# A change to a kernel

A Trainium2 kernel in raw Bass. Each change is traced through the code before it is run; then its result is given, and at the end why.

## The inputs

From the reference program:

~~~python
kernel_name = 'mk_seq_postln_d2_jaxref_r8_af72a7'
~~~

The reference program's inputs, by name, type and shape:

~~~text
L0_attn_x: float32 [2, 1024, 256]
L0_attn_Wq: float32 [256, 256]
L0_attn_bq: float32 [256]
L0_attn_Wk: float32 [256, 64]
L0_attn_bk: float32 [64]
L0_attn_Wv: float32 [256, 64]
L0_attn_bv: float32 [64]
L0_attn_Wo: float32 [256, 256]
L0_attn_bo: float32 [256]
L0_attn_alpha: float32 [16]
L0_ffn_weight: float32 [256, 256]
L0_ffn_bias: float32 [256]
L1_attn_Wq: float32 [256, 256]
L1_attn_bq: float32 [256]
L1_attn_Wk: float32 [256, 256]
L1_attn_bk: float32 [256]
L1_attn_Wv: float32 [256, 256]
L1_attn_bv: float32 [256]
L1_attn_Wo: float32 [256, 256]
L1_attn_bo: float32 [256]
L1_ffn_gate_w: float32 [8, 256]
L1_ffn_wg: float32 [8, 256, 128]
L1_ffn_wu: float32 [8, 256, 128]
L1_ffn_wd: float32 [8, 128, 256]
L1_ffn_sg: float32 [256, 256]
L1_ffn_su: float32 [256, 256]
L1_ffn_sd: float32 [256, 256]
~~~

## The kernel

This version passes the check below. Parts that the changes do not touch are left out, as marked.

~~~python
from contextlib import ExitStack
import numpy as np
import concourse.bass as bass
from concourse import mybir
F32 = mybir.dt.float32
BF16 = mybir.dt.bfloat16
I32 = mybir.dt.int32
U32 = mybir.dt.uint32
ACT = mybir.ActivationFunctionType
ALU = mybir.AluOpType
AX = mybir.AxisListType
P = 128
# ... lines 13 to 16 left out
CT = 4
# ... lines 18 to 22 left out
NG = HEADS // GH
NI = NB * NG
EXPERTS = 8
# ... lines 26 to 31 left out
FIRST = 3
BOUND = 40.0
class Count:
    def __init__(self, eng, sem, base=0):
        self.eng, self.sem, self.base, self.n = eng, sem, base, 0
    def inc(self, ins):
        ins.then_inc(self.sem, 1)
        self.n += 1
    def then(self, ins):
        self.inc(ins)
        self.eng.wait_ge(self.sem, FIRST + self.base + self.n)
def build(nc, a, out):
    ctx = ExitStack()
    with ctx:
        def sb(name, shape, dt=F32):
            return ctx.enter_context(nc.sbuf_tensor(name, shape, dt))
        def sem(name):
            return ctx.enter_context(nc.semaphore(name))
        ps = ctx.enter_context(nc.psum_tensor("ps", [P, 8, 512], F32))
        ident = sb("ident", [P, P])
# ... lines 52 to 56 left out
        shared_mem = sb("shared_mem", [P, 12288])
# ... lines 58 to 64 left out
        w1qkv = sb("w1qkv", [P, 2, 768])
# ... lines 66 to 73 left out
        small = sb("small", [P, 6, 80])
        lens = sb("lens", [P, CT * 2 * HEADS])
        blk = sb("blk", [P, 4, 32])
        gatew = sb("gatew", [P, 2, EXPERTS])
        iota8 = sb("iota8", [P, EXPERTS])
# ... lines 79 to 86 left out
        wd = heads_mem[:, 4096:6144].rearrange("p (e n) -> p e n", e=EXPERTS)
# ... lines 88 to 90 left out
        qT = shared_mem[:, 0:4096].bitcast(BF16).rearrange("p (b h n) -> p b h n", b=2, h=GH)
        kT = shared_mem[:, 4096:8192].bitcast(BF16).rearrange("p (b h n) -> p b h n", b=2, h=GH)
        qs = shared_mem[:, 8192:10240].bitcast(BF16).rearrange("p (t h n) -> p t h n", t=TPB, h=GH)
        ks = shared_mem[:, 10240:12288].bitcast(BF16).rearrange("p (t h n) -> p t h n", t=TPB, h=GH)
        xs = shared_mem[:, 0:1024].rearrange("p (t n) -> p t n", t=CT)
        xT = shared_mem[:, 1024:2048].rearrange("p (k n) -> p k n", k=2)
        qk = shared_mem[:, 2048:4096].rearrange("p (t n) -> p t n", t=CT)
        w_ffn = shared_mem[:, 4096:5120].rearrange("p (t n) -> p t n", t=CT)
        tmp1 = shared_mem[:, 5120:7168].rearrange("p (t n) -> p t n", t=CT)
        tmp2 = shared_mem[:, 7168:9216].rearrange("p (t n) -> p t n", t=CT)
        yst = shared_mem[:, 9216:10240].rearrange("p (g n) -> p g n", g=NG // 2)
        w_proj = shared_mem[:, 10240:11264].rearrange("p (t n) -> p t n", t=CT)
        aT = shared_mem[:, 11264:11776].bitcast(BF16).rearrange("p (k n) -> p k n", k=2)
        a4 = shared_mem[:, 11776:12288].bitcast(BF16).rearrange("p (t n) -> p t n", t=CT)
# ... lines 105 to 107 left out
        quant1 = shared_mem[:, 0:1024].rearrange("p (t n) -> p t n", t=CT)
        quant2 = shared_mem[:, 1024:2048].rearrange("p (t n) -> p t n", t=CT)
# ... lines 110 to 114 left out
        causal = probs_mem[:, 0:1024]
        masked = probs_mem[:, 1024:2048]
        rowmax = probs_mem[:, 4096:4160].rearrange("p (m n) -> p m n", m=2)
        hT = probs_mem[:, 0:5120].rearrange("p (e n) -> p e n", e=NE)
# ... lines 119 to 130 stand in the diff
        block = ctx.enter_context(nc.Block())
        programs = {e: [] for e in ("sync", "gpsimd", "scalar", "vector", "tensor")}
        names = ("sync", "gpsimd", "scalar", "vector", "tensor")
        starts = []
        def loop_sem(name, by=FIRST):
            s = sem(name)
            starts.append((s, by))
            return s
        def alone(eng):
            eng.sem_inc(s_alone, 1)
# ... lines 141 to 155 left out
        loads = {
            "x0": [(xres[:, 0:CT, :], x_in[:, 0:CT, :]), (ident[:, :], a["ident"])],
            "w4": [(w4raw, a["w4"].rearrange("(k p) n -> p k n", p=P)), (identb[:, :], a["identb"])],
            "qkv": [(w0qkv, a["w0qkv"].rearrange("(k p) n -> p k n", p=P)),
                    (b_qkv[0][:, :], a["b_qkv0"].to_broadcast([P, 384])),
                    (alpha[:, :], a["alpha"].to_broadcast([P, HEADS])),
                    (rope[:, :, :, :], a["rope"])],
            "x": [(xres[:, CT:NT, :], x_in[:, CT:NT, :])],
            "late": [(wo[:, :, :], a["wo0"].rearrange("g p n -> p g n")),
                     (w1qkv[:, :, :], a["w1qkv"].rearrange("(k p) n -> p k n", p=P)),
                     (b_qkv[1][:, :], a["b_qkv1"].to_broadcast([P, 768])),
                     (b_o[0][:, :], a["bo0"].to_broadcast([P, C])),
                     (b_o[1][:, :], a["bo1"].to_broadcast([P, C])),
                     (b_ffn[:, :], a["b4"].to_broadcast([P, C])),
# ... lines 170 to 172 left out
        s_load = {group: sem(f"s_load_{group}") for group in loads}
# ... lines 174 to 189 left out
        class Norm:
            def __init__(self, dve, c, s, w, slot, slots=1):
                self.dve, self.k, self.c, self.w, self.slot = dve, Count(dve, s, c * NORM_COUNT), c, w, slot
                self.slots = slice(slot, slot + slots)
            def sum(self, banks, summed, c=None, w=None):
                c, w = self.c if c is None else c, self.w if w is None else w
                nc.vector.tensor_tensor(w, ps[:, banks:banks + 2, :].rearrange("p k (t n) -> p (k t) n", n=C),
                                        xres[:, bass.ds(c * CT, CT), :], ALU.add).then_inc(summed, 1)
# ... lines 198 to 229 left out
        def mxfp4(k, x, o, rows, buffers):
# ... lines 231 to 239 left out
            def wide(s):
                return s.rearrange("p (t b o) -> p t b o", t=rows, o=1).to_broadcast([P, rows, C // 32, 32])
# ... lines 242 to 262 left out
        def y_of(c, odd):
            first = (c // 2) * 2 * NG + c % 2 if isinstance(c, int) else 2 * NG + (c - 2)
# ... lines 265 to 268 left out
        def x_of(c):
            return xres[:, bass.ds(c * CT, CT), :]
        def add_bias(m, layer, s_xb):
            nc.gpsimd.tensor_tensor(x_of(m), x_of(m), b_o[layer][:, None, :].to_broadcast([P, CT, C]),
                                    ALU.add).then_inc(s_xb, 1)
        def stage_y(pool, m, layer, s_proj, s_yst, s_xb):
            pool.wait_ge(s_proj, FIRST + m)
            alone(pool)
            nc.gpsimd.tensor_tensor(yst, y_of(m, 0), y_of(m, 1), ALU.add).then_inc(s_yst, 1)
# ... lines 278 to 285 left out
        class FirstChunk:
            def __init__(self, layer):
                self.layer = layer
                self.s_yst, self.s_xb = loop_sem(f"s_yst{layer}"), loop_sem(f"s_xb{layer}")
                self.s_proj, self.s_summed = loop_sem(f"s_proj{layer}"), loop_sem(f"s_summed{layer}")
                self.s_norm, self.s_scale = loop_sem(f"s_norm{layer}"), loop_sem(f"s_scale{layer}")
                self.s_dve_norm = loop_sem(f"s_dve_norm{layer}")
                self.s_a4, self.s_dve_quant = loop_sem(f"s_a4{layer}"), loop_sem(f"s_dve_quant{layer}")
                self.s_half_y, self.s_half = sem(f"s_half_y{layer}"), sem(f"s_half{layer}")
                self.s_half_sum = sem(f"s_half_sum{layer}")
            def stage(self, g, m):
                dst = (first_yst, yst)[m]
                nc.gpsimd.tensor_tensor(dst[:, g, :], y_of(m, 0)[:, g, :], y_of(m, 1)[:, g, :], ALU.add
                                        ).then_inc(self.s_half_y, 1)
            def project(self, pe, half):
# ... lines 301 to 303 left out
                for t in range(2):
                    for g in range(NG // 2):
                        last = nc.tensor.matmul(ps[:, 7, t * C:(t + 1) * C],
# ... lines 307 to 309 left out
            def sum(self, dve):
                dve.wait_ge(self.s_xb, FIRST + 1)
                for half in range(2):
                    dve.wait_ge(self.s_half, half + 1)
                    nc.vector.tensor_tensor(first_w[:, 2 * half:2 * half + 2, :],
                                            ps[:, 7, :].rearrange("p (t n) -> p t n", n=C),
                                            xres[:, 2 * half:2 * half + 2, :], ALU.add).then_inc(self.s_half_sum, 1)
            def norm(self, dve):
                dve.wait_ge(self.s_half_sum, 2)
                dve.sem_inc(self.s_proj, 1)
                dve.sem_inc(self.s_summed, 1)
                norm = Norm(dve, 0, self.s_dve_norm, first_w, 1)
                norm.stats()
                dve.sem_inc(self.s_scale, 1)
                norm.apply(x_of(0)).then_inc(self.s_norm, 1)
            def quantise(self, dve, m):
                k = Count(dve, self.s_dve_quant, m * QUANT_COUNT)
# ... lines 327 to 332 stand in the diff
                self.kh = KEYS_OF[layer]
                self.nqk = (320, 512)[layer]
                self.nh = self.nqk // HD
                self.count = (17, 2)[layer]
                self.s_xs = loop_sem(f"s_xs{layer}")
                self.s_xt_ps = loop_sem(f"s_xt_ps{layer}")
                self.s_xT = loop_sem(f"s_xT{layer}")
                self.s_qkv_ps = loop_sem(f"s_qkv_ps{layer}")
                self.s_raw = loop_sem(f"s_raw{layer}")
                self.s_vals = loop_sem(f"s_vals{layer}")
                self.s_biased = loop_sem(f"s_biased{layer}")
                self.s_squares = loop_sem(f"s_squares{layer}")
                self.s_cos = loop_sem(f"s_cos{layer}")
                self.s_sin = loop_sem(f"s_sin{layer}")
                self.s_dve = loop_sem(f"s_proj_dve{layer}")
                self.s_heads = loop_sem(f"s_heads{layer}")
            def turn_x(self, pe, m):
                pe.wait_ge(self.s_xs, FIRST + m + 1)
                if self.layer == 1:
                    pe.wait_ge(self.s_raw, FIRST + m)
                pe.wait_ge(self.s_xT, FIRST + m)
                for t in range(CT):
                    for kk in range(2):
                        last = nc.tensor.transpose(ps[:, 6 + kk, t * P:(t + 1) * P],
                                                   xs[:, t, kk * P:(kk + 1) * P], ident[:, :])
                last.then_inc(self.s_xt_ps, 1)
            def products(self, pe, m):
                pe.wait_ge(self.s_xT, FIRST + m + 1)
                pe.wait_ge(self.s_biased, FIRST + m)
                w = w0qkv if self.layer == 0 else w1qkv[:, :, :]
                for t in range(CT):
                    for o, i, n in (((ps[:, 2 + t, 0:384], 0, 384),) if self.layer == 0 else
                                    ((ps[:, 2 + t, :], 0, 512),
                                     (ps[:, 6 + t // 2, (t % 2) * 256:(t % 2) * 256 + 256], 512, 256))):
                        for kk in range(2):
                            last = nc.tensor.matmul(o, xT[:, kk, t * P:(t + 1) * P], w[:, kk, i:i + n],
                                                    start=kk == 0, stop=kk == 1)
                last.then_inc(self.s_qkv_ps, 1)
            def keep_xT(self, act, m):
                act.wait_ge(self.s_xt_ps, FIRST + m + 1)
                act.wait_ge(self.s_qkv_ps, FIRST + m)
                nc.scalar.copy(xT, ps[:, 6:8, :]).then_inc(self.s_xT, 1)
# ... lines 375 to 378 left out
            def keep_values(self, act, m):
                act.wait_ge(self.s_qkv_ps, FIRST + m + 1)
                act.wait_ge(self.s_vals, FIRST + m)
                nc.scalar.copy(values_raw.rearrange("p (b t) n -> p b t n", b=2),
                               ps[:, 6:8, :].rearrange("p b (t n) -> p b t n", t=2)).then_inc(self.s_raw, 1)
# ... lines 384 to 401 left out
            def bias(self, dve, m, b, t0):
# ... lines 403 to 406 left out
                vec.tensor_tensor(qk[:, :, 0:self.nqk], ps[:, 2:6, 0:self.nqk],
                                  b_qkv[self.layer][:, None, 0:self.nqk].to_broadcast([P, CT, self.nqk]),
                                  ALU.add).then_inc(self.s_biased, 1)
# ... lines 410 to 443 left out
            def finish(self, dve, m, b, t0):
# ... lines 445 to 468 left out
        def head():
            p = Projection(0)
            s_w4 = loop_sem("s_w4")
            s_w4q, s_w4t = sem("s_w4q"), sem("s_w4t")
            @on("scalar")
            def _(act):
                loaded(act, "x0")
                nc.scalar.copy(xs, xres[:, 0:CT, :]).then_inc(p.s_xs, 1)
                p.keep_xT(act, 0)
                loaded(act, "x")
                with act.Fori(1, NC) as m:
                    act.wait_ge(p.s_xt_ps, FIRST + m)
                    nc.scalar.copy(xs, x_of(m)).then_inc(p.s_xs, 1)
# ... lines 482 to 485 left out
            def _(pe):
# ... lines 487 to 492 left out
                pt = ps[:, 0, 0:256].bitcast(BF16)
                for kk in range(2):
                    for r in range(2):
                        last = nc.tensor.transpose(pt[:, kk * C + r * P:kk * C + (r + 1) * P],
                                                   a4[:, r, kk * P:(kk + 1) * P], identb[:, :])
                last.then_inc(s_w4t, 1)
                with pe.Fori(1, NC) as m:
                    p.turn_x(pe, m)
# ... lines 501 to 512 left out
            def _(dve):
                loaded(dve, "w4")
                k = Count(dve, s_w4)
                mxfp4(k, w4raw, a4[:, 0:2, :], 2, (tmp1, tmp2)).then_inc(s_w4q, 1)
                dve.wait_ge(s_w4t, 1)
                nc.vector.tensor_copy(wq4[:, :, :], ps[:, 0, 0:256].bitcast(BF16).rearrange("p (k n) -> p k n", k=2))
                loaded(dve, "qkv")
                with dve.Fori(0, NB) as b:
                    for h in range(2):
# ... lines 522 to 525 left out
                        p.finish(dve, m, b, h * CT)
            barrier()
        STEPS = [(c, kt) for c in range(2) for kt in range(4 * c + 4)]
        NS = len(STEPS)
# ... lines 530 to 535 stand in the diff
        class Operands:
            def __init__(self, layer, tag):
                self.kh = KEYS_OF[layer]
                self.units = [("q", n) for n in range(GH)] + [("k", n) for n in range(self.kh)]
                self.s_split = loop_sem(f"s_split{tag}{layer}")
                self.s_dve = loop_sem(f"s_split_dve{tag}{layer}")
                self.s_turned = loop_sem(f"s_turned{tag}{layer}")
                self.s_operand = loop_sem(f"s_operand{tag}{layer}")
            def split(self, dve, i, kinds="qk", count=None):
                count = i if count is None else count
                vec = nc.vector
                for kind in kinds:
                    k = Count(dve, self.s_dve, count * 2 * SPLIT + SPLIT * (kind == "k"))
# ... lines 549 to 561 left out
                    k.then(vec.tensor_tensor(rest, s3, slot(slots[0][0]), ALU.subtract))
                    k.then(vec.tensor_copy(slot(slots[1][0]), rest))
                    vec.tensor_copy(slot(slots[1][1]), slot(slots[1][0]))
                    last = vec.tensor_tensor(slot(slots[2][0]), rest, slot(slots[1][0]), ALU.subtract)
                    last.then_inc(self.s_split, 1)
                    dve.wait_ge(self.s_split, FIRST + 2 * count + (1 if kind == "q" else 2))
                    assert k.n == SPLIT
# ... lines 569 to 593 left out
        def maxima(layer, scores_ops):
            kh = KEYS_OF[layer]
            ops = Operands(layer, "_max")
            s_ones = sem(f"s_max_ones{layer}")
            s_zero = sem(f"s_max_zero{layer}")
            s_no_shift = sem(f"s_no_shift{layer}")
            s_strip = sem(f"s_strip{layer}")
            s_longest = sem(f"s_longest{layer}")
            s_over = sem(f"s_over{layer}")
            s_guard = sem(f"s_guard{layer}")
            s_flag = sem(f"s_flag{layer}")
            s_row = loop_sem(f"s_row{layer}")
            s_read = loop_sem(f"s_row_read{layer}")
            s_dve = loop_sem(f"s_max_dve{layer}")
# ... lines 608 to 620 left out
            def fill(dve):
                vec = nc.vector
                dve.wait_ge(s_strip, 1)
                with dve.Fori(0, NI) as i:
# ... lines 625 to 628 left out
                    for n in range(NR):
# ... lines 630 to 633 left out
                        vec.tensor_tensor(masked[:, 0:w], rows, causal[:, T - w:T], ALU.add).then_inc(s_read, 1)
# ... lines 635 to 646 left out
            def _(dve):
# ... lines 648 to 655 left out
                if layer == 0:
                    vec.tensor_reduce(guard[:, 0:1], alpha[:, :], AX.X, ALU.max,
# ... lines 658 to 660 left out
                    scores_ops.split(dve, 0)
                else:
                    dve.wait_ge(s_no_shift, 1)
                    scores_ops.split(dve, 0)
                    dve.wait_ge(s_over, 1)
                    vec.tensor_tensor(guard[:, 0:1], guard[:, 2:3], guard[:, 3:4], ALU.mult).then_inc(s_guard, 1)
# ... lines 667 to 674 left out
            def _(pe):
                pe.wait_ge(s_flag, 1)
                large = pe.value_load(flag[0:1, 0:1], min_val=0, max_val=1)
                with pe.If(large > 0):
                    with pe.Fori(0, NI) as i:
                        for n in range(len(ops.units)):
                            ops.turn(pe, i, None, n)
                        pe.wait_ge(ops.s_operand, FIRST + len(ops.units) * (i + 1))
                        for n in range(NR):
# ... lines 684 to 686 left out
                            for half in range((w + 511) // 512):
                                last = nc.tensor.matmul(ps[:, 2 * (n % 2) + half, 0:min(512, w - 512 * half)],
                                                        qT[:, 0, h, t * P:(t + 1) * P],
                                                        kT[:, 0, h if kh == GH else 0,
                                                           512 * half:min(512 * half + 512, w)],
# ... lines 692 to 698 stand in the diff
            s_exp = loop_sem(f"s_exp{layer}")
            s_mask = loop_sem(f"s_mask{layer}")
            s_av = loop_sem(f"s_av{layer}")
# ... lines 702 to 706 left out
            NU = len(ops.units)
# ... lines 708 to 720 left out
            def take(dve, i, c):
                dve.wait_ge(s_out_ps, FIRST + 2 * i + c + 1)
                nc.vector.tensor_copy(raw, ps[:, 6, :]).then_inc(s_taken, 1)
            def normalise(dve, i, buf, c):
                dve.wait_ge(s_taken, FIRST + 2 * i + c + 1)
                k = Count(dve, s_den, 6 * i + 3 * c)
                k.then(nc.vector.transpose(den[:, :], raw))
                sums = den[:, :].rearrange("p (j r) -> p j r", r=32)[:, :, HD * (1 - buf):HD * (1 - buf) + 1]
                k.then(nc.vector.reciprocal(rsum[:, buf, :, buf:buf + 1], sums))
                k.then(nc.vector.transpose(den[:, :].rearrange("p (j a r) -> p j a r", a=2, r=HD),
                                           rsum[:, buf, :, :, None].to_broadcast([P, CH // 32, 2, HD])))
                nc.vector.tensor_tensor(yT[:, i, c * CH:(c + 1) * CH], raw, den[:, :],
                                        ALU.mult).then_inc(s_y, 1)
                dve.wait_ge(s_y, FIRST + 2 * i + c + 1)
            @on("vector")
            def _(dve):
                vec = nc.vector
                ops.copy_first(dve, vec.tensor_copy, 0)
                values(dve, 0, 0)
                dve.wait_ge(ops.s_turned, FIRST + NU)
                ops.split(dve, 1)
                def body(i, buf, more):
                    last_but_one = isinstance(i, int) and i == NI - 2
                    if more:
                        if last_but_one:
                            first.sum(dve)
                        take(dve, i, 0)
                        for n in range(NU):
                            ops.operand(dve, i + 1, 1 - buf, n)
# ... lines 750 to 752 left out
                        if last_but_one and layer == 0:
                            first.norm(dve)
                    else:
                        take(dve, i, 0)
# ... lines 757 to 762 stand in the diff
                        ops.split(dve, i + 2, "q")
                    take(dve, i, 1)
# ... lines 765 to 770 stand in the diff
            @on("tensor")
            def _(pe):
                ops.turn_first(pe)
                def scores(i, buf, s):
                    c, kt = STEPS[s]
                    lo = P * max(kt - 4 * c, 0)
                    for pair in range(2):
                        n = 2 * s + pair
                        pe.wait_ge(s_exp, FIRST + i * 2 * NS + n - 2)
                        for h in (2 * pair, 2 * pair + 1):
                            last = nc.tensor.matmul(ps[:, 2 * (n % 3) + h % 2, 0:CH - lo],
# ... lines 782 to 785 left out
                def values_product(i, buf, s):
# ... lines 787 to 789 left out
                    if s in DIAG:
                        pe.wait_ge(s_mask, FIRST + i * len(DIAG) + DIAG.index(s) + 1)
                    if kt == 0:
                        pe.wait_ge(s_taken, FIRST + 2 * i + c)
                    for h in range(GH):
                        last = nc.tensor.matmul(ps[32 * h:32 * h + 32, 6, lo:CH],
# ... lines 796 to 802 left out
                def operands(i):
                    pe.wait_ge(ops.s_operand, FIRST + NU * (i + 1))
# ... lines 805 to 807 left out
                def body(i, buf, more):
                    pe.wait_ge(s_vstat, FIRST + i + 1)
                    for s in range(LAG, NS):
                        scores(i, buf, s)
                        if isinstance(i, int) and i == NI - 2 and (s, 1) == TURNS[0]:
                            pe.wait_ge(first.s_half_sum, 2)
                        if more and (s, 0) in TURNS[:NU]:
                            ops.turn(pe, i + 1, 1 - buf, TURNS.index((s, 0)))
# ... lines 816 to 821 stand in the diff
                        operands(i + 1)
                    for s in range(LAG):
                        if more:
                            scores(i + 1, 1 - buf, s)
                        values_product(i, buf, NS - LAG + s)
                items(pe, body)
            @on("scalar")
            def _(act):
# ... lines 830 to 835 stand in the diff
                        n_out = sum(n in ends for n in done)
                        n_av = len(done) - n_out
                        if back >= 0:
# ... lines 839 to 847 left out
                        for pair in range(2):
                            n = 2 * s + pair
                            act.wait_ge(s_scores, FIRST + 2 * NS * i + n + 1)
                            nc.scalar.activation(probs[:, s % PRING, 2 * pair:2 * pair + 2, 0:CH - lo],
                                                 ps[:, 2 * (n % 3):2 * (n % 3) + 2, 0:CH - lo],
                                                 ACT.Exp).then_inc(s_exp, 1)
                ops.copy_first(act, nc.scalar.copy, 1)
                items(act, body)
            @on("gpsimd")
            def _(pool):
                def body(i, buf, more):
                    for d, s in enumerate(DIAG):
                        pool.wait_ge(s_exp, FIRST + i * 2 * NS + 2 * s + 2)
                        alone(pool)
# ... lines 862 to 865 left out
                        if not more and d < NG // 2:
                            if d == 0:
                                pool.wait_ge(ops.s_turned, FIRST + NU * NI)
                            first.stage(d, 1)
                def stage_first():
                    pool.wait_ge(s_y, FIRST + NI)
                    pool.wait_ge(s_vstat, FIRST + NI // 2)
                    for g in range(NG // 2):
                        first.stage(g, 0)
# ... lines 875 to 877 left out
                pool.wait_ge(first.s_half_y, NG)
                nc.gpsimd.sem_inc(first.s_yst, 2)
            if finish:
                finish(lambda eng: eng.wait_ge(ops.s_split, FIRST + 2 * NI))
            barrier()
        def middle(first):
            p = Projection(1)
            s_yst, s_xb, s_proj, s_summed = first.s_yst, first.s_xb, first.s_proj, first.s_summed
            s_norm, s_scale, s_a4, s_dve_norm = first.s_norm, first.s_scale, first.s_a4, first.s_dve_norm
# ... lines 887 to 889 left out
            def _(act):
                for c in range(NC):
# ... lines 892 to 895 left out
                    nc.scalar.copy(aT, ps[:, 6, :].bitcast(BF16).rearrange("p (k n) -> p k n", k=2)).then_inc(s_aT, 1)
# ... lines 897 to 899 left out
                    act.wait_ge(p.s_xt_ps, FIRST + c)
                    act.wait_ge(s_x2, FIRST + c)
                    apply_norm(xs, w_ffn, 0).then_inc(p.s_xs, 1)
                    p.keep_xT(act, c)
                    if c + 1 < NC:
                        apply_norm(x_of(c + 1), w_proj, 1).then_inc(s_norm, 1)
                    act.wait_ge(p.s_xs, FIRST + c + 1)
                    nc.scalar.copy(x_of(c), xs).then_inc(s_x2, 1)
# ... lines 908 to 910 left out
            def _(pool):
                for c in range(NC):
# ... lines 913 to 915 left out
                    nc.gpsimd.tensor_tensor(x_of(c), x_of(c), b_ffn[:, None, :].to_broadcast([P, CT, C]),
                                            ALU.add).then_inc(s_xf, 1)
# ... lines 918 to 956 left out
            def _(dve):
                def sum_y(norm, m):
                    dve.wait_ge(s_proj, FIRST + m + 1)
                    dve.wait_ge(s_xb, FIRST + m + 1)
                    dve.wait_ge(s_norm, FIRST + m)
                    norm.sum(0, s_summed, m, w_proj)
                for c in range(NC):
# ... lines 964 to 971 left out
                    dve.wait_ge(p.s_xs, FIRST + c)
                    norm.sum(2, s_ffn_sum, c)
                    norm.stats()
                    dve.sem_inc(s_scale, 1)
                    if c > 0:
                        p.sines(dve, *place(c - 1))
                        p.lengths(dve, c - 1)
                        p.finish(dve, *place(c - 1))
                    if c + 1 < NC:
                        dve.wait_ge(s_a4t, FIRST + c + 1)
                        first.quantise(dve, c + 1)
# ... lines 983 to 985 left out
                p.finish(dve, *place(NC - 1))
            barrier()
        expert_weights = {
            "first": [(wg.rearrange("p k (e n) -> p k e n", e=EXPERTS)[:, kk], a["wg"].rearrange(
                "e (k p) n -> p k e n", p=P)[:, kk]) for kk in range(2)] +
                     [(wu.rearrange("p k (e n) -> p k e n", e=EXPERTS)[:, kk], a["wu"].rearrange(
                         "e (k p) n -> p k e n", p=P)[:, kk]) for kk in range(2)] +
# ... lines 993 to 998 left out
        def load_experts(heads_split):
            @on("sync")
            def _(sp):
                heads_split(sp)
                for dst, src in expert_weights["first"]:
# ... lines 1004 to 1018 stand in the diff
                o = out.rearrange("(t p) n -> p t n", p=P)
                with sp.Fori(0, NC) as c:
                    sp.wait_ge(s_o, FIRST + c + 1)
# ... lines 1022 to 1028 left out
            def _(act):
                def stage_x(m):
                    act.wait_ge(s_norm, FIRST + m + 1)
                    act.wait_ge(s_xt_ps, FIRST + m)
                    nc.scalar.copy(xs, x_of(m)).then_inc(s_xs, 1)
# ... lines 1034 to 1056 stand in the diff
                def project(m):
                    pe.wait_ge(s_yst, FIRST + m + 1)
                    if not isinstance(m, int) or m > 0:
                        pe.wait_ge(s_final, FIRST + m - 1)
                    project_y(s_proj)
                def turn_x(m):
                    pe.wait_ge(s_xs, FIRST + m + 1)
                    pe.wait_ge(s_h, FIRST + NE * m - (NE - EXPERTS))
                    for t in range(CT):
                        for kk in range(2):
                            last = nc.tensor.transpose(ps[:, 2 + kk, t * P:(t + 1) * P],
                                                       xs[:, t, kk * P:(kk + 1) * P], ident[:, :])
# ... lines 1069 to 1079 stand in the diff
                        last = nc.tensor.transpose(ps[0:32, 3, 0:256].bitcast(BF16)[:, t * P:(t + 1) * P],
                                                   cws[:, t, :], identb[:, :])
                    last.then_inc(s_cwt, 1)
                def body(c, before, behind):
                    for e in range(NE):
                        pe.wait_ge(s_h, FIRST + NE * c + e - 1)
                        for m, (we, ws) in enumerate(((wg, sg), (wu, su))):
                            for kk in range(2):
                                w = (we[:, kk, e * P:(e + 1) * P] if e < EXPERTS else
                                     ws[:, kk, (e - EXPERTS) * P:(e - EXPERTS + 1) * P])
# ... lines 1090 to 1097 stand in the diff
                                             ).then_inc(s_sel, 1)
                        if isinstance(c, int) and c == 0 and e == EXPERTS - 1:
                            pe.wait_ge(s_down_w, 16 * len(expert_weights["second"]))
                        if behind and e == 1:
                            project(c + 1)
                    if behind:
                        turn_x(c + 1)
                    pe.wait_ge(s_h, FIRST + NE * (c + 1) - 1)
                    for t in range(CT):
                        for e in range(NE):
                            if t == 0 and e == NE - 1:
                                pe.wait_ge(s_h, FIRST + NE * (c + 1))
                            w = wd[:, e, :] if e < EXPERTS else sd[:, e - EXPERTS, :]
                            last = nc.tensor.matmul(ps[:, t // 2, (t % 2) * C:(t % 2) * C + C],
                                                    hT[:, e, t * P:(t + 1) * P], w,
                                                    start=e == 0, stop=e == NE - 1)
                        if t == CT - 1:
# ... lines 1115 to 1174 stand in the diff
                        dve.wait_ge(s_down, FIRST + c)
                    u = ps[:, 5 + 2 * (e % 2), :]
                    o = vec.tensor_tensor(hT[:, e, :], silu[:, e % 2, :], u, ALU.mult)
                    o.then_inc(s_mul, 1)
                    dve.wait_ge(s_mul, FIRST + NE * c + e + 1)
                    if e < EXPERTS:
                        dve.wait_ge(s_sel, FIRST + EXPERTS * c + e + 1)
                        vec.tensor_tensor(hT[:, e, :], hT[:, e, :], ps[:, 2 + e % 2, :], ALU.mult).then_inc(s_h, 1)
                    else:
                        dve.sem_inc(s_h, 1)
# ... lines 1185 to 1190 left out
                def body(c, before, behind):
                    for e in range(NE):
                        if before and e == 0:
                            dve.wait_ge(s_down, FIRST + c)
                            end = Norm(dve, c - 1, s_dve_end, w_end, 1)
# ... lines 1196 to 1207 left out
                        if behind and e == 6:
                            norm.scale()
                        if behind and e == 7:
# ... lines 1211 to 1220 stand in the diff
                end.sum(0, s_final)
                end.stats()
                dve.wait_ge(s_stored, 16 * NC)
                end.apply(obuf).then_inc(s_o, 1)
        first = [FirstChunk(layer) for layer in range(2)]
        head()
        scores_ops = [Operands(layer, "") for layer in range(2)]
        maxima(0, scores_ops[0])
        attention(0, scores_ops[0], first[0])
        middle(first[0])
        @on("sync")
        def _(sp):
# ... lines 1233 to 1240 stand in the diff
        programs["gpsimd"].insert(0, start)
        def emit(name):
            def program(eng):
# ... lines 1244 to 1261 left out
def kernel(**inputs):
# ... lines 1263 to 1266 left out
    sel = np.zeros((32, EXPERTS, P), np.float32)
    for part in range(3):
        for e in range(EXPERTS):
            sel[part * EXPERTS + e, e] = 1
# ... lines 1271 to 1303 left out
~~~

## The check

Each version is built for the chip and then run in the instruction-level simulator with its race detector on. The run must end, and the outputs must be finite and agree with the reference within bounds. A version can fail by a data race, a semaphore race, a deadlock, NaN or inf, wrong values, a read of memory that it has not written, or a refusal by the build. The simulator fills memory that was never written with NaN and refuses most reads of bytes that still belong to an earlier tile.

## Change 1, to the kernel above

~~~diff
--- before.py
+++ after.py
@@ -119,12 +119,11 @@
         silu = shared_mem[:, 5120:6144].rearrange("p (b n) -> p b n", b=2)
         w_end = shared_mem[:, 3072:4096].rearrange("p (t n) -> p t n", t=CT)
         obuf = shared_mem[:, 4096:5120].rearrange("p (t n) -> p t n", t=CT)
-        cws = shared_mem[:, 6144:6208].bitcast(BF16).rearrange("p (t n) -> p t n", t=CT)
+        cws = w1qkv[:, 1, 0:64].bitcast(BF16).rearrange("p (t n) -> p t n", t=CT)
         cwT = shared_mem[0:32, 6272:6528].bitcast(BF16)
         sel = w1qkv[0:32, 0, 0:512].bitcast(BF16).rearrange("p (e n) -> p e n", e=EXPERTS)
         s_exp_w = sem("s_exp_w")
         s_down_w = sem("s_down_w")
-        s_cws0 = sem("s_cws0")
         s_alone = sem("s_alone")
         s_phase = sem("s_phase")
         s_wo1 = sem("s_wo1")
@@ -327,6 +326,92 @@
                 dve.wait_ge(self.s_norm, FIRST + m + 1)
                 mxfp4(k, x_of(m), a4, CT, (quant1, quant2) if m == 0 else (tmp1, tmp2)).then_inc(self.s_a4, 1)
                 assert k.n == QUANT_COUNT, k.n
+        GATE_COUNT = 14
+        class Gates:
+            def __init__(self):
+                self.s_xs, self.s_xt_ps, self.s_xT = loop_sem("s_moe_xs"), loop_sem("s_moe_xt_ps"), loop_sem("s_moe_xT")
+                self.s_logit, self.s_shift, self.s_soft = loop_sem("s_logit"), loop_sem("s_shift"), loop_sem("s_soft")
+                self.s_dve, self.s_cws = loop_sem("s_dve_gate"), loop_sem("s_cws")
+                self.s_half_turned, self.s_half_xT, self.s_unused = sem("s_half_turned"), sem("s_half_xT"), sem("s_unused")
+            def logits(self, pe, m, bank):
+                for t in range(CT):
+                    for kk in range(2):
+                        last = nc.tensor.matmul(ps[:, bank, 8 * t:8 * t + 8], xT[:, kk, t * P:(t + 1) * P],
+                                                gatew[:, kk, :], start=kk == 0, stop=kk == 1)
+                last.then_inc(self.s_logit, 1)
+            def exp(self, act, m):
+                act.wait_ge(self.s_shift, FIRST + m + 1)
+                nc.scalar.activation(small[:, 2, 0:32], small[:, 1, 0:32], ACT.Exp).then_inc(self.s_soft, 1)
+            def choose(self, dve, m, bank):
+                vec = nc.vector
+                k = Count(dve, self.s_dve, m * GATE_COUNT)
+                def v(n):
+                    return small[:, n, 0:32].rearrange("p (t e) -> p t e", t=CT)
+                def col(n, m=0):
+                    return small[:, 5, 16 * m + 4 * n:16 * m + 4 * n + 4]
+                def wide(s):
+                    return s.rearrange("p (t o) -> p t o", o=1).to_broadcast([P, CT, EXPERTS])
+                dve.wait_ge(self.s_logit, FIRST + m + 1)
+                lg = ps[:, bank, 0:32].rearrange("p (t e) -> p t e", t=CT)
+                k.then(vec.tensor_reduce(col(0), lg, AX.X, ALU.max))
+                vec.tensor_tensor(v(1), lg, wide(col(0)), ALU.subtract).then_inc(self.s_shift, 1)
+                dve.wait_ge(self.s_soft, FIRST + m + 1)
+                k.then(vec.tensor_reduce(col(1), v(2), AX.X, ALU.add))
+                k.then(vec.reciprocal(col(1), col(1)))
+                k.then(vec.tensor_tensor(v(0), v(2), wide(col(1)), ALU.mult))
+                alone(dve)
+                for t in range(CT):
+                    last = vec.max(small[:, 3, 8 * t:8 * t + 8], small[:, 0, 8 * t:8 * t + 8])
+                k.then(last)
+                alone(dve)
+                idx = small[:, 4, 0:32].bitcast(U32)
+                for t in range(CT):
+                    last = vec.max_index(idx[:, 8 * t:8 * t + 8], small[:, 3, 8 * t:8 * t + 8],
+                                         small[:, 0, 8 * t:8 * t + 8])
+                k.then(last)
+                top = v(3)
+                i4 = idx.rearrange("p (t e) -> p t e", t=CT)
+                vec.tensor_copy(small[:, 5, 32:40].rearrange("p (t m) -> p t m", t=CT), i4[:, :, 0:2])
+                k.then(vec.tensor_tensor(col(2), top[:, :, 0], top[:, :, 1], ALU.add))
+                pick = small[:, 5, 32:40].rearrange("p (t m) -> p t m", t=CT)
+                io = iota8[:, None, :].to_broadcast([P, CT, EXPERTS])
+                k.then(vec.reciprocal(col(2), col(2)))
+                vec.tensor_tensor(col(0, 1), top[:, :, 0], col(2), ALU.mult)
+                vec.tensor_tensor(col(1, 1), top[:, :, 1], col(2), ALU.mult)
+                vec.tensor_tensor(v(0), io, pick[:, :, 0:1].to_broadcast([P, CT, EXPERTS]), ALU.is_equal)
+                k.then(vec.tensor_tensor(v(1), io, pick[:, :, 1:2].to_broadcast([P, CT, EXPERTS]),
+                                         ALU.is_equal))
+                vec.tensor_tensor(v(0), v(0), wide(col(0, 1)), ALU.mult)
+                k.then(vec.tensor_tensor(v(1), v(1), wide(col(1, 1)), ALU.mult))
+                k.then(vec.tensor_tensor(v(0), v(0), v(1), ALU.add))
+                k.then(vec.tensor_copy(cws[:, :, 0:8], v(0)))
+                k.then(vec.tensor_tensor(v(1), v(0), cws[:, :, 0:8], ALU.subtract))
+                k.then(vec.tensor_copy(cws[:, :, 8:16], v(1)))
+                vec.tensor_tensor(cws[:, :, 16:24], v(1), cws[:, :, 8:16], ALU.subtract).then_inc(self.s_cws, 1)
+                assert k.n == GATE_COUNT, k.n
+            def first_turn(self, pe, kk):
+                pe.wait_ge(self.s_xs, FIRST + 1)
+                if kk == 1:
+                    pe.wait_ge(self.s_half_xT, 1)
+                for t in range(CT):
+                    last = nc.tensor.transpose(ps[:, 7, t * P:(t + 1) * P], xs[:, t, kk * P:(kk + 1) * P], ident[:, :])
+                last.then_inc(self.s_half_turned, 1)
+            def first_logits(self, pe):
+                pe.wait_ge(self.s_half_xT, 2)
+                self.logits(pe, 0, 7)
+            def first_x(self, dve, s_norm):
+                dve.wait_ge(s_norm, FIRST + 1)
+                nc.vector.tensor_copy(xs, x_of(0)).then_inc(self.s_xs, 1)
+                nc.vector.memset(cws[:, :, 24:32], 0.0).then_inc(self.s_unused, 1)
+            def first_choose(self, dve):
+                for kk in range(2):
+                    dve.wait_ge(self.s_half_turned, kk + 1)
+                    nc.vector.tensor_copy(xT[:, kk, :], ps[:, 7, :]).then_inc(self.s_half_xT, 1)
+                dve.sem_inc(self.s_xt_ps, 1)
+                dve.wait_ge(self.s_half_xT, 2)
+                dve.sem_inc(self.s_xT, 1)
+                dve.wait_ge(self.s_unused, 1)
+                self.choose(dve, 0, 7)
         class Projection:
             def __init__(self, layer):
                 self.layer = layer
@@ -530,6 +615,7 @@
         SPLIT = 3
         TURNS = [(5, 1), (6, 0), (6, 1), (7, 0), (7, 1), (8, 0), (8, 1), (9, 0)]
         FIRST_CHUNK = (2, 4)
+        FIRST_GATES = (4, 6, 8)
         LAG = 2
         def turned(bank=7):
             return ps[:, bank, :].bitcast(BF16)
@@ -692,7 +778,7 @@
                                                         start=True, stop=True)
                             last.then_inc(s_row, 1)
             barrier()
-        def attention(layer, ops, first, finish=None):
+        def attention(layer, ops, first, gates=None, finish=None):
             kh = KEYS_OF[layer]
             s_vstat = loop_sem(f"s_vstat{layer}")
             s_scores = loop_sem(f"s_scores{layer}")
@@ -757,6 +843,8 @@
                         normalise(dve, i, buf, 0)
                         if layer == 0:
                             first.quantise(dve, 0)
+                        if gates:
+                            gates.first_choose(dve)
                     after = more and not (isinstance(i, int) and i + 2 >= NI)
                     if after:
                         dve.wait_ge(ops.s_turned, FIRST + NU * (i + 2))
@@ -765,6 +853,7 @@
                     normalise(dve, i, buf, 1)
                     if last_but_one and layer == 1:
                         first.norm(dve)
+                        gates.first_x(dve, first.s_norm)
                     if after:
                         ops.split(dve, i + 2, "k")
                 items(dve, body)
@@ -816,6 +905,11 @@
                         values_product(i, buf, s - LAG)
                         if more and (s, 1) in TURNS[:NU]:
                             ops.turn(pe, i + 1, 1 - buf, TURNS.index((s, 1)))
+                        if gates and not more and s in FIRST_GATES:
+                            if FIRST_GATES.index(s) < 2:
+                                gates.first_turn(pe, FIRST_GATES.index(s))
+                            else:
+                                gates.first_logits(pe)
                         if isinstance(i, int) and i == NI - 2 and s in FIRST_CHUNK:
                             first.project(pe, FIRST_CHUNK.index(s))
                     if more:
@@ -830,6 +924,8 @@
                 def body(i, buf, more):
                     for s, (c, kt) in enumerate(STEPS):
                         lo = P * max(kt - 4 * c, 0)
+                        if gates and not more and s == 10:
+                            gates.exp(act, 0)
                         back = s - PRING
                         ends = [3, NS - 1]
                         done = [n for n in range(max(back + 1, 0))]
@@ -1004,15 +1100,14 @@
                     sp.dma_start(dst, src).then_inc(s_exp_w, 16)
                 for dst, src in expert_weights["second"]:
                     sp.dma_start(dst, src).then_inc(s_down_w, 16)
-        def tail(first, layer=1):
+        def tail(first, gates_of, layer=1):
             s_yst, s_xb, s_proj, s_summed = first.s_yst, first.s_xb, first.s_proj, first.s_summed
             s_norm, s_dve_norm = first.s_norm, first.s_dve_norm
-            s_xs, s_xt_ps, s_xT = loop_sem("s_moe_xs"), loop_sem("s_moe_xt_ps"), loop_sem("s_moe_xT")
-            s_logit, s_shift, s_soft = loop_sem("s_logit"), loop_sem("s_shift"), loop_sem("s_soft")
-            s_cws, s_cwt, s_cwT = loop_sem("s_cws"), loop_sem("s_cwt"), loop_sem("s_cwT")
+            s_xs, s_xt_ps, s_xT, s_cws = gates_of.s_xs, gates_of.s_xt_ps, gates_of.s_xT, gates_of.s_cws
+            s_cwt, s_cwT = loop_sem("s_cwt"), loop_sem("s_cwT")
             s_gu, s_silu, s_mul, s_h = loop_sem("s_gu"), loop_sem("s_silu"), loop_sem("s_mul"), loop_sem("s_h")
             s_down, s_final, s_o = loop_sem("s_down"), loop_sem("s_final"), loop_sem("s_o")
-            s_dve_gate, s_dve_end, s_sel = loop_sem("s_dve_gate"), loop_sem("s_dve_end"), loop_sem("s_sel")
+            s_dve_end, s_sel = loop_sem("s_dve_end"), loop_sem("s_sel")
             s_stored = loop_sem("s_stored", 16)
             @on("sync")
             def _(sp):
@@ -1034,23 +1129,20 @@
                 def gates(m):
                     act.wait_ge(s_xt_ps, FIRST + m + 1)
                     nc.scalar.copy(xT, ps[:, 2:4, :]).then_inc(s_xT, 1)
-                    act.wait_ge(s_shift, FIRST + m + 1)
-                    nc.scalar.activation(small[:, 2, 0:32], small[:, 1, 0:32], ACT.Exp).then_inc(s_soft, 1)
+                    gates_of.exp(act, m)
                 def body(c, before, behind):
                     for e in range(NE):
                         act.wait_ge(s_gu, FIRST + NE * c + e + 1)
                         act.wait_ge(s_mul, FIRST + NE * c + e - 1)
                         nc.scalar.activation(silu[:, e % 2, :], ps[:, 4 + 2 * (e % 2), :], ACT.Silu
                                              ).then_inc(s_silu, 1)
-                        if e == 1:
+                        if e == 0:
                             act.wait_ge(s_cwt, FIRST + c + 1)
                             nc.scalar.copy(cwT, ps[0:32, 3, 0:256].bitcast(BF16)).then_inc(s_cwT, 1)
                         if behind and e == 8:
                             stage_x(c + 1)
                     if behind:
                         gates(c + 1)
-                stage_x(0)
-                gates(0)
                 chunks(act, body)
             @on("tensor")
             def _(pe):
@@ -1069,11 +1161,7 @@
                     last.then_inc(s_xt_ps, 1)
                 def logits(m):
                     pe.wait_ge(s_xT, FIRST + m + 1)
-                    for t in range(CT):
-                        for kk in range(2):
-                            last = nc.tensor.matmul(ps[:, 2, 8 * t:8 * t + 8], xT[:, kk, t * P:(t + 1) * P],
-                                                    gatew[:, kk, :], start=kk == 0, stop=kk == 1)
-                    last.then_inc(s_logit, 1)
+                    gates_of.logits(pe, m, 2)
                 def turn_gates(m):
                     pe.wait_ge(s_cws, FIRST + m + 1)
                     for t in range(CT):
@@ -1090,8 +1178,9 @@
                                 last = nc.tensor.matmul(ps[:, 4 + 2 * (e % 2) + m, :], w, xT[:, kk, :],
                                                         start=kk == 0, stop=kk == 1)
                         last.then_inc(s_gu, 1)
+                        if e == 0:
+                            turn_gates(c)
                         if e == 1:
-                            turn_gates(c)
                             pe.wait_ge(s_cwT, FIRST + c + 1)
                         for n in ((), (0, 1))[e == 1] if e < 2 else (e,) if e < EXPERTS else ():
                             nc.tensor.matmul(ps[:, 2 + n % 2, :], sel[:, n, :], cwT[:, :], start=True, stop=True
@@ -1115,60 +1204,11 @@
                             last.then_inc(s_down, 1)
                         if behind and t == 0:
                             logits(c + 1)
-                turn_x(0)
-                logits(0)
                 pe.wait_ge(s_exp_w, 16 * len(expert_weights["first"]))
                 chunks(pe, body)
-            GATE_COUNT = 14
             @on("vector")
             def _(dve):
                 vec = nc.vector
-                def gates(m):
-                    k = Count(dve, s_dve_gate, m * GATE_COUNT)
-                    def v(n):
-                        return small[:, n, 0:32].rearrange("p (t e) -> p t e", t=CT)
-                    def col(n, m=0):
-                        return small[:, 5, 16 * m + 4 * n:16 * m + 4 * n + 4]
-                    def wide(s):
-                        return s.rearrange("p (t o) -> p t o", o=1).to_broadcast([P, CT, EXPERTS])
-                    dve.wait_ge(s_logit, FIRST + m + 1)
-                    lg = ps[:, 2, 0:32].rearrange("p (t e) -> p t e", t=CT)
-                    k.then(vec.tensor_reduce(col(0), lg, AX.X, ALU.max))
-                    vec.tensor_tensor(v(1), lg, wide(col(0)), ALU.subtract).then_inc(s_shift, 1)
-                    dve.wait_ge(s_soft, FIRST + m + 1)
-                    k.then(vec.tensor_reduce(col(1), v(2), AX.X, ALU.add))
-                    k.then(vec.reciprocal(col(1), col(1)))
-                    k.then(vec.tensor_tensor(v(0), v(2), wide(col(1)), ALU.mult))
-                    alone(dve)
-                    for t in range(CT):
-                        last = vec.max(small[:, 3, 8 * t:8 * t + 8], small[:, 0, 8 * t:8 * t + 8])
-                    k.then(last)
-                    alone(dve)
-                    idx = small[:, 4, 0:32].bitcast(U32)
-                    for t in range(CT):
-                        last = vec.max_index(idx[:, 8 * t:8 * t + 8], small[:, 3, 8 * t:8 * t + 8],
-                                             small[:, 0, 8 * t:8 * t + 8])
-                    k.then(last)
-                    top = v(3)
-                    i4 = idx.rearrange("p (t e) -> p t e", t=CT)
-                    vec.tensor_copy(small[:, 5, 32:40].rearrange("p (t m) -> p t m", t=CT), i4[:, :, 0:2])
-                    k.then(vec.tensor_tensor(col(2), top[:, :, 0], top[:, :, 1], ALU.add))
-                    pick = small[:, 5, 32:40].rearrange("p (t m) -> p t m", t=CT)
-                    io = iota8[:, None, :].to_broadcast([P, CT, EXPERTS])
-                    k.then(vec.reciprocal(col(2), col(2)))
-                    vec.tensor_tensor(col(0, 1), top[:, :, 0], col(2), ALU.mult)
-                    vec.tensor_tensor(col(1, 1), top[:, :, 1], col(2), ALU.mult)
-                    vec.tensor_tensor(v(0), io, pick[:, :, 0:1].to_broadcast([P, CT, EXPERTS]), ALU.is_equal)
-                    k.then(vec.tensor_tensor(v(1), io, pick[:, :, 1:2].to_broadcast([P, CT, EXPERTS]),
-                                             ALU.is_equal))
-                    vec.tensor_tensor(v(0), v(0), wide(col(0, 1)), ALU.mult)
-                    k.then(vec.tensor_tensor(v(1), v(1), wide(col(1, 1)), ALU.mult))
-                    k.then(vec.tensor_tensor(v(0), v(0), v(1), ALU.add))
-                    k.then(vec.tensor_copy(cws[:, :, 0:8], v(0)))
-                    k.then(vec.tensor_tensor(v(1), v(0), cws[:, :, 0:8], ALU.subtract))
-                    k.then(vec.tensor_copy(cws[:, :, 8:16], v(1)))
-                    vec.tensor_tensor(cws[:, :, 16:24], v(1), cws[:, :, 8:16], ALU.subtract).then_inc(s_cws, 1)
-                    assert k.n == GATE_COUNT, k.n
                 def expert(c, e):
                     dve.wait_ge(s_silu, FIRST + NE * c + e + 1)
                     if e == 0:
@@ -1211,10 +1251,7 @@
                             norm.apply(x_of(c + 1)).then_inc(s_norm, 1)
                         expert(c, e)
                     if behind:
-                        gates(c + 1)
-                vec.memset(cws[:, :, 24:32], 0.0).then_inc(s_cws0, 1)
-                dve.wait_ge(s_cws0, 1)
-                gates(0)
+                        gates_of.choose(dve, c + 1, 2)
                 chunks(dve, body)
                 dve.wait_ge(s_down, FIRST + NC)
                 end = Norm(dve, NC - 1, s_dve_end, w_end, 1)
@@ -1233,8 +1270,9 @@
             sp.dma_start(wo[:, :, :], a["wo1"].rearrange("g p n -> p g n")).then_inc(s_wo1, 16)
             sp.wait_ge(s_wo1, 16)
         maxima(1, scores_ops[1])
-        attention(1, scores_ops[1], first[1], load_experts)
-        tail(first[1])
+        gates = Gates()
+        attention(1, scores_ops[1], first[1], gates, load_experts)
+        tail(first[1], gates)
         def start(pool):
             for s, by in starts:
                 pool.sem_inc(s, by)
~~~

### Trace

1. Hunks in order.
 - cws moves from `shared_mem[:, 6144:6208]` to `w1qkv[:, 1, 0:64]`; `s_cws0` goes.
 - A class `Gates` gathers the gate code, with eight loop semaphores and three plain ones, and adds `first_turn`, `first_logits`, `first_x`, `first_choose` on bank 7.
 - `FIRST_GATES = (4, 6, 8)` is new, and `attention` takes `gates`.
 - Vector, item NI-2: `gates.first_x` after `first.norm`. Vector, last item: `first_choose` after `normalise(.., 0)`.
 - Tensor, last item: turns at s = 4 and 6, logits at s = 8. Scalar, last item: `gates.exp` at s = 10.
 - `tail` drops `stage_x(0)`, `gates(0)`, `turn_x(0)`, `logits(0)` and the cws memset; `turn_gates` and the cwT copy move from e = 1 to e = 0.
 - The call sites pass `gates`.

2. New place of cws. 64 fp32 columns bitcast to 128 bf16, as 4 x 32: the shape is unchanged. The old place lay inside kT (4096:8192), which attention still uses. `sel` covers w1qkv row 0 only, partitions 0 to 31. The readers of w1qkv as weights are the products of `middle`, which ends with `barrier()`. Whether a left-out line puts another view in row 1 cannot be seen. All 32 columns are written: 0:24 by `choose`, 24:32 by the memset.

3. Are xs and xT free during the last item? They are shared_mem 0:1024 and 1024:2048. qT is 8192 bf16, so its buffer 0 is columns 0:2048 and buffer 1 is 2048:4096. NI = NB * NG, and `NG // 2` pairs groups, so NI is even; buffers alternate from 0, which gives NI-2 buffer 0 and NI-1 buffer 1. The overlay is therefore exactly the buffer of item NI-2.
 Its last readers are the score matmuls of NI-2. `first_x` follows `take(dve, i, 1)`, which waits `s_out_ps` at FIRST + 2(NI-2) + 2. That increment comes from the value products after the last scores of NI-2 on the tensor queue, and the Trainium skill's page on TensorE states that matmuls start and complete in program order. No operand for an item NI exists to refill buffer 0.

4. x_of(0) is read by `first_x` after `dve.wait_ge(s_norm, FIRST + 1)`. `s_norm` starts at 3 and `norm.apply(x_of(0)).then_inc(self.s_norm, 1)` makes it 4. The wait is satisfied and covers the write.

5. Bank 7 before the first turn. Earlier users are the turns of operands for NI-1 and the projection of the first chunk. `operands(i + 1)` waits `s_operand` at FIRST + NU*NI before scores of NI-1, so those copies have left the bank. The projection's reads ended at `s_half_sum` 2, for which the tensor engine waited. Scores use banks 0 to 5 and products bank 6. No turn runs in the last item, since `more` is false.

6. Bank 7 within the new code. Turn kk = 0: 4 transposes fill 512 columns, then `s_half_turned` = 1. Vector waits 1, copies, and `s_half_xT` = 1. Turn kk = 1 waits that 1 before overwriting, and sets `s_half_turned` = 2. The copy sets `s_half_xT` = 2; logits wait for 2, then write columns 0:32. Each t closes its kk pair before the next `start`, so clearing the bank's bits harms no open group. Vector reads logits after `s_logit` 4. Every handover here has a wait.

7. Could the queues deadlock? Tensor at s = 4 of NI-1 waits `s_xs` 4, given by vector at the end of body NI-2. That needs only products of NI-2 already issued and vector's own norm. Tensor at s = 5 issues `values_product` 3, ending c = 0; vector passes `take(i, 0)` and reaches `first_choose`. At s = 6, product 4 needs `s_taken`, already given by that take, and turn 1 needs the first copy, which needs only turn 0. At s = 8, logits need the second copy.
 Scalar stops at s = 10 for `s_shift`. Scores 8 of tensor need at most n - 2 = 15 exponentials, meaning step 7, pair 0, which scalar passes before s = 10. Product 6 needs older exponentials still. Steps 8 and 9 of scalar need scores 8 and 9; logits lie between these and are free by then. Vector then resumes with `s_soft` 4. The chain has no cycle.

8. Gate arithmetic. Counted waits in `choose`: maximum, sum, reciprocal, product, max, max_index, sum, reciprocal, is_equal, product, sum, copy, subtraction, copy: 14, equal to GATE_COUNT. For m = 1 the base is 14 and the first wait is 3 + 14 + 1. Dependent vector reads each follow a counted wait, an `s_soft` wait or `s_unused`. Scalar's write of `small[:, 2]` follows `s_shift`. Whether an omitted view shares `small` in attention is not printed.

9. Semaphores shared with the tail. After the first chunk `s_xs`, `s_xt_ps`, `s_xT`, `s_cws` and `s_logit` each stand at 4. Tail trip m = 1: `stage_x(1)` waits `s_xt_ps` 4, `turn_x(1)` waits `s_xs` 5, `logits(1)` waits `s_xT` 5: same values as before. The incrementing engine changes for some of them, from vector to scalar or tensor. Could two increments then meet one wait? `barrier()` stands between attention and tail, which orders them.

10. Waits lost with the removed blocks: `logits(0)`'s `s_xT` wait guarded the tail's xT reads; tensor already waited `s_half_xT` 2 and the barrier follows. `stage_x(0)`'s `s_norm` wait is now in `first_x`. `s_cws0` is replaced by `s_unused`, awaited before `choose`. The `s_exp_w` wait stays ahead of `chunks(pe, body)`.

11. The move to e = 0. Tensor issues gate and up products of e = 0 into banks 4 and 5, then waits `s_cws` FIRST + c + 1, and writes bank 3. For c = 0 that came from attention. For c = 1, `choose` runs at the end of vector's body 0, before its e = 0 work, and needs logits and exp from body 0 only.
 Bank 3's earlier use by turn_x was read by scalar's xT copy, which `logits` awaited. Scalar overwrites cwT after `s_gu` FIRST + NE*c + 1, later in tensor order than every sel matmul of chunk c - 1. Tensor at e = 1 still waits `s_cwT` before sel reads cwT and reuses bank 3. Scalar's silu of e = 0 precedes its `s_cwt` wait, and `s_cwt` needs no silu of this chunk. A middle trip and the last behave alike.

12. Legality and names. DMA and gpsimd touch no new PSUM. `first_turn` writes fp32 in PSUM from fp32; vector copies fp32 from PSUM to SBUF. `gates` is None for layer 0, and `gates.first_x` sits under `layer == 1`. Two semaphores net are added; the full total cannot be formed.

13. Weighing. No fault was reached. The riskiest new access is xs written over qT buffer 0 while the last item still runs; `take(dve, i, 1)` of NI-2 and the alternation of buffers close it. The remaining doubt is left-out views of `w1qkv` row 1 and `small`. The forecast is a pass.

Verdict before the run: it passes the check (chance of passing: 84 in 100).

### Result

The version passed the check.

## Why change 1 passed

A near version deadlocked:

~~~text
DeadlockException: Deadlock detected!
simulate(): machine quiescent with 28 timeline(s) still parked — deadlock:
  core 0 I-1610: parked on SemWait { wait: SyncWait { sync_type: semaphore, id: 226, ant_name: Some("s_scores1"), wait_mode: sem_ge_imm, wait_value: Some(182), wait_reg: None }, receive_overhead_ns: 8 }
  core 0 I-4345: parked on SemWait { wait: SyncWait { sync_type: semaphore, id: 230, ant_name: Some("s_out_ps1"), wait_mode: sem_ge_imm, wait_value: Some(18), wait_reg: None }, receive_overhead_ns: 7 }
[cut]
~~~

From that version to this one:

~~~diff
--- before.py
+++ after.py
@@ -854,4 +854,5 @@
                     if last_but_one and layer == 1:
                         first.norm(dve)
+                        gates.first_x(dve, first.s_norm)
                     if after:
                         ops.split(dve, i + 2, "k")
~~~

The easiest break is the new handover in layer 1's last item. After `scores` step 4 the tensor queue runs `first_turn`, whose `pe.wait_ge(self.s_xs, FIRST + 1)` needs 4, while `loop_sem` starts it at 3. The one increment before the tail comes from `gates.first_x(dve, first.s_norm)`, run by vector at the end of item NI-2 behind `take(dve, i, 1)`, which needs only products already issued by then.

The near version lacks exactly that call. Its message fits: NS is 12, so scalar's 182 = 3 + 24·7 + 10 + 1 is the first pair of step 5 in item 7, the scores behind the stuck turn. Vector's 18 = 3 + 2·7 + 0 + 1 is `take` of item 7, c = 0; its increment follows product 3, issued at s = 5. Tensor's own entry is cut; by the code it cannot pass `s_xs` at 4 in that version.

The rule, from the code: every wait needs an increment that is reached without passing that wait.

`first_x` also fills `xs` and zeroes `cws[:, :, 24:32]`. It may overwrite qT buffer 0 there, because the `s_out_ps` wait in the `take` ahead of it is met only after the last scores of NI-2 and, by the Trainium skill's TensorE page, matmuls complete in program order.

On a chip. No chip run of this version is shown, and a pass in the simulator leaves that open.

The trace in hindsight. The forecast was right. Step 7 decided it: it named `s_xs` 4, its giver at the end of body NI-2, and why that giver does not wait for the last item. The near version's deadlock is exactly that increment missing. Rechecked: 14 counted waits, net two semaphores, buffer 0 as columns 0:2048, `s_xs` 5 for `turn_x(1)`, 15 exponentials for scores 8.

Step 3's alternation of buffers rests on `items`, whose body is left out, and step 7 did not mention scalar's left-out waits for the probs ring. Steps 2 and 8 left open other views of `w1qkv` row 1 and `small`; the pass settles these for the simulator only.

To carry over. When a first iteration is moved into an earlier phase, find for each wait it brings along the instruction that now gives the increment, and check that this instruction is reached without needing anything queued behind the wait.
